# A change to a kernel

A Trainium2 kernel in raw Bass. Each change is traced through the code before it is run; then its result is given, and at the end why.

## The inputs

From the reference program:

~~~python
kernel_name = 'mk_dlrm_tower_d1_rec_r8_44a446'
~~~

The reference program's inputs, by name, type and shape:

~~~text
r_bottom_mlp_out: float32 [512, 128]
ids: int32 [512, 27]
tbl_0: float32 [1250, 128]
tbl_1: float32 [125000, 128]
tbl_2: float32 [12500, 128]
tbl_3: float32 [12500, 128]
tbl_4: float32 [1250, 128]
tbl_5: float32 [1250, 128]
tbl_6: float32 [1000, 128]
tbl_7: float32 [1250, 128]
tbl_8: float32 [1250, 128]
tbl_9: float32 [12500, 128]
tbl_10: float32 [12500, 128]
tbl_11: float32 [1000, 128]
tbl_12: float32 [12500, 128]
tbl_13: float32 [1000, 128]
tbl_14: float32 [1000, 128]
tbl_15: float32 [1250, 128]
tbl_16: float32 [1250, 128]
tbl_17: float32 [1000, 128]
tbl_18: float32 [1250, 128]
tbl_19: float32 [1250, 128]
tbl_20: float32 [12500, 128]
tbl_21: float32 [1000, 128]
tbl_22: float32 [12500, 128]
tbl_23: float32 [1250, 128]
tbl_24: float32 [12500, 128]
tbl_25: float32 [1250, 128]
tbl_26: float32 [1000, 128]
W_top1: float32 [607, 512]
b_top1: float32 [512]
W_top2: float32 [512, 256]
b_top2: float32 [256]
W_top3: float32 [256, 1]
~~~

## The kernel

This version passes the check below.

~~~python
from contextlib import ExitStack
import concourse.bass as bass
from concourse import mybir
F32 = mybir.dt.float32
F32R = mybir.dt.float32r
I32 = mybir.dt.int32
ALU = mybir.AluOpType
ACT = mybir.ActivationFunctionType
P = 128
QUAD = 32
NQ = P // QUAD
FG = 4
HOT_MOST = 6
def runs(features):
    found = []
    for f in features:
        if found and found[-1][0] + found[-1][1] == f:
            found[-1][1] += 1
        else:
            found.append([f, 1])
    return [tuple(r) for r in found]
def build_dlrm(nc, bottom_in, ids_in, tables, W1_in, b1_in, W2_in, b2_in, W3_in, out):
    B, F = ids_in.shape
    D = bottom_in.shape[1]
    H1, H2 = W1_in.shape[1], W2_in.shape[1]
    TILES = B // P
    LAST = TILES - 1
    M1, M2 = H1 // P, H2 // P
    NPAIR = F * (F - 1) // 2
    COLS = F - 1
    JB = -(-COLS // NQ)
    NVEC = M1 + 2 * M2
    SMALL = [f for f in range(F) if tables[f].shape[0] <= 8 * P]
    HOT = SMALL[-HOT_MOST:]
    NH = len(HOT)
    VH = tables[HOT[0]].shape[0]
    KT = -(-VH // P)
    VP = VH // KT
    assert VP * KT == VH and all(tables[f].shape[0] == VH for f in HOT)
    GROUPS = [list(range(f, min(f + FG, a + n))) for a, n in runs([f for f in range(F) if f not in HOT])
              for f in range(a, a + n, FG)]
    GROUPS[-1:] = [GROUPS[-1][:-1], GROUPS[-1][-1:]]
    NG = len(GROUPS)
    AFTER_GRAM, MID_LAYER1, LATE_LAYER1, AFTER_LAYER1, MID_LAYER2 = (
        range(0, 1), range(1, 2), range(2, 3), range(3, NG - 2), range(NG - 2, NG))
    NBANK = [len(range(k, NG, 2)) for k in range(2)]
    def first_tile_groups(h):
        return range(2 * h, min(2 * h + 2, NG)) if h < NH - 1 else range(min(2 * h, NG), NG)
    CHUNK = 8
    CHUNKS = QUAD // CHUNK
    GW = P
    assert M1 == 4 and M2 == 2 and D == P and B % P == 0 and F <= QUAD and W1_in.shape[0] == 2 * D + NPAIR
    assert NQ * COLS <= GW
    with ExitStack() as ctx:
        def sb(name, shape, dt=F32):
            return ctx.enter_context(nc.sbuf_tensor(name, shape, dt))
        def psum(name, shape):
            return ctx.enter_context(nc.psum_tensor(name, shape, F32))
        def sem(name):
            return ctx.enter_context(nc.semaphore(name))
        ids = sb("ids", [P, (TILES + 1) * F], I32)
        ids_now = sb("ids_now", [P, F], I32)
        ids_float = sb("ids_float", [P, TILES, F])
        idsT = sb("idsT", [F, TILES * P], F32R)
        pick = sb("pick", [F, NH, P], F32R)
        hot_ids = sb("hot_ids", [P, NH, TILES * P])
        row_ints = sb("row_ints", [P, KT], I32)
        row_number = sb("row_number", [P, KT])
        table_raw = sb("table_raw", [P, 2, KT * D])
        table_hi = sb("table_hi", [P, 2, KT * D], F32R)
        table_lo = sb("table_lo", [P, 2, KT * D], F32R)
        onehot = sb("onehot", [P, 2, KT, TILES * P], F32R)
        found = sb("found", [P, NH, TILES * P])
        rows = sb("rows", [P, F - NH, D])
        embed = sb("embed", [P, QUAD, NQ, QUAD])
        pairs = sb("pairs", [P, JB, P])
        bottom = sb("bottom", [P, TILES, D])
        bottomT = sb("bottomT", [P, TILES * P])
        ident = sb("ident", [P, P])
        w_pairs = sb("w_pairs", [P, JB, H1])
        w_bot = sb("w_bot", [P, 2, H1])
        w_bottom = sb("w_bottom", [P, H1])
        w2 = sb("w2", [P, M1, H2])
        vec_rows = sb("vec_rows", [NVEC, P])
        vecs = sb("vecs", [P, NVEC])
        b1, b2, w3 = vecs[:, 0:M1], vecs[:, M1:M1 + M2], vecs[:, M1 + M2:]
        h1 = sb("h1", [P, M1, P])
        h2 = sb("h2", [P, M2, P])
        y = sb("y", [1, B])
        turned = [psum(f"turned{k}", [P, FG, P]) for k in range(2)]
        gram = [psum(f"gram{k}", [P, CHUNK * GW]) for k in range(2)]
        h1_ps = [psum(f"h1_ps{k}", [P, 4 * P]) for k in range(2)]
        y_ps = gram[1][0:1, 4 * P:5 * P]
        bottom_ps, idsT_ps, vecs_ps = h1_ps[0], h1_ps[1], turned[0][:, 0, 0:NVEC]
        found_ps = [gram[k][:, 0:TILES * P] for k in range(2)]
        hot_ids_ps = [gram[k][:, 4 * P:4 * P + TILES * P] for k in range(2)]
        ids_loaded = sem("ids_loaded")
        bottom_loaded = sem("bottom_loaded")
        w_bot_loaded = sem("w_bot_loaded")
        w_pairs_loaded = sem("w_pairs_loaded")
        w2_loaded = sem("w2_loaded")
        vecs_loaded = sem("vecs_loaded")
        table_loaded = [sem(f"table_loaded{h}") for h in range(NH)]
        gathered = [sem(f"gathered{f}") for f in range(F)]
        ids_padded = sem("ids_padded")
        ids_staged = sem("ids_staged")
        group_started = sem("group_started")
        w_zeroed = sem("w_zeroed")
        ident_zeroed = sem("ident_zeroed")
        ident_ready = sem("ident_ready")
        rows_counted = sem("rows_counted")
        zeros_set = sem("zeros_set")
        ids_floated = sem("ids_floated")
        row_number_set = sem("row_number_set")
        idsT_turned = sem("idsT_turned")
        idsT_ready = sem("idsT_ready")
        pick_ready = sem("pick_ready")
        hot_ids_spread = sem("hot_ids_spread")
        hot_ids_ready = sem("hot_ids_ready")
        table_hi_ready = sem("table_hi_ready")
        table_split = sem("table_split")
        onehot_ready = sem("onehot_ready")
        hot_summed = sem("hot_summed")
        found_ready = sem("found_ready")
        w_bottom_ready = sem("w_bottom_ready")
        bottom_turned = sem("bottom_turned")
        bottomT_ready = sem("bottomT_ready")
        vecs_turned = sem("vecs_turned")
        vecs_ready = sem("vecs_ready")
        group_turned = sem("group_turned")
        bank_copied = [sem(f"bank{k}_copied") for k in range(2)]
        hot_by_act = sem("hot_by_act")
        gram_ready = sem("gram_ready")
        pairs_by_dve = sem("pairs_by_dve")
        pairs_by_act = sem("pairs_by_act")
        h1_summed = sem("h1_summed")
        h1_by_dve = sem("h1_by_dve")
        h1_by_act = sem("h1_by_act")
        h2_summed = sem("h2_summed")
        h2_by_dve = sem("h2_by_dve")
        h2_by_act = sem("h2_by_act")
        y_summed = sem("y_summed")
        gram_free = sem("gram_free")
        y_ready = sem("y_ready")
        y_stored = sem("y_stored")
        block = ctx.enter_context(nc.Block())
        cold_slot = {f: k for k, f in enumerate(f for g in GROUPS for f in g)}
        def h1_part(m):
            k = 0 if m == M1 - 1 else m // (M1 // 2)
            c = M1 // 2 if m == M1 - 1 else m % (M1 // 2)
            return h1_ps[k][:, c * P:(c + 1) * P]
        def h2_half(m):
            return gram[m // (M2 // 2)][:, (m % (M2 // 2)) * P:(m % (M2 // 2) + 1) * P]
        def copy_group(copy, g):
            f, n = GROUPS[g][0], len(GROUPS[g])
            return copy(embed[:, :, :, f:f + n].rearrange("d g q f -> d q g f"),
                        turned[g % 2][:, 0:n, :].rearrange("d f (q g) -> d q g f", q=NQ))
        def copy_pairs(copy, c, quarters):
            for q in quarters:
                own = gram[c % 2][q * QUAD:(q + 1) * QUAD, :].rearrange("i (g c) -> i c g", c=GW)
                s0 = q * QUAD + c * CHUNK
                for lane in range(NQ):
                    n = len(range(lane, COLS, NQ))
                    first = q * COLS + lane
                    last = copy(pairs[lane * QUAD:(lane + 1) * QUAD, 0:n, s0:s0 + CHUNK],
                                own[:, first:first + NQ * (n - 1) + 1:NQ, :])
            return last
        @block.sync
        def _(sp):
            sp.dma_start(ids[:, 0:TILES * F], ids_in.rearrange("(p t) f -> p (t f)", t=TILES)).then_inc(ids_loaded, 16)
            def load_table(h):
                src = tables[HOT[h]].rearrange("(p k) d -> p (k d)", k=KT)
                for a, b in ((0, VP // 16 * 16), (VP // 16 * 16, VP)):
                    sp.dma_start(table_raw[a:b, h % 2, :], src[a:b, :]).then_inc(table_loaded[h], 16)
            load_table(0)
            sp.dma_start(bottom[:, :, :], bottom_in.rearrange("(p t) d -> p t d", t=TILES)).then_inc(bottom_loaded, 16)
            load_table(1)
            sp.dma_start(vec_rows[0:M1, :], b1_in.rearrange("(m p) -> m p", p=P)).then_inc(vecs_loaded, 16)
            sp.dma_start(vec_rows[M1:M1 + M2, :], b2_in.rearrange("(m p) -> m p", p=P)).then_inc(vecs_loaded, 16)
            sp.dma_start(vec_rows[M1 + M2:, :], W3_in.rearrange("(m p) o -> m (p o)", p=P)).then_inc(vecs_loaded, 16)
            sp.wait_ge(w_zeroed, 2)
            for h in range(2, NH):
                sp.wait_ge(table_split, h - 1)
                load_table(h)
                for j in range(h - 1, F, NH - 2):
                    lane, jb = (j - 1) % NQ, (j - 1) // NQ
                    r0 = D + j * (j - 1) // 2
                    sp.dma_start(w_pairs[lane * QUAD:lane * QUAD + j, jb, :],
                                 W1_in[r0:r0 + j, :]).then_inc(w_pairs_loaded, 16)
            sp.dma_start(w_bot[:, 0, :], W1_in[0:D, :]).then_inc(w_bot_loaded, 16)
            sp.dma_start(w_bot[:, 1, :], W1_in[D + NPAIR:, :]).then_inc(w_bot_loaded, 16)
            sp.dma_start(w2[:, :, :], W2_in.rearrange("(m p) n -> p m n", p=P)).then_inc(w2_loaded, 16)
            sp.wait_ge(y_ready, TILES)
            sp.dma_start(out.rearrange("b o -> o b"), y[:, :]).then_inc(y_stored, 16)
            sp.wait_ge(y_stored, 16)
        @block.gpsimd
        def _(pool):
            pool.memset(ident[:, :], 0.0).then_inc(ident_zeroed, 1)
            pool.wait_ge(ident_zeroed, 1)
            pool.affine_select(out=ident[:, :], in_=ident[:, :], compare_op=ALU.not_equal, fill=1.0,
                               base=0, pattern=[[-1, P]], channel_multiplier=1).then_inc(ident_ready, 1)
            pool.iota(row_ints[:, :], [[1, KT]], 0, KT).then_inc(rows_counted, 1)
            pool.memset(w_pairs[:, 2:, :], 0.0).then_inc(w_zeroed, 1)
            with pool.Fori(0, TILES) as t:
                for n, group in enumerate(GROUPS):
                    pool.wait_ge(ids_staged, t * NG + n + 1)
                    pool.sem_inc(group_started, 1)
                    for f in group:
                        pool.indirect_dma_start(
                            out=rows[:, cold_slot[f], :], out_offset=None, in_=tables[f],
                            in_offset=bass.IndirectOffsetOnAxis(ap=ids_now[:, f:f + 1], axis=0),
                        ).then_inc(gathered[f], 16)
        @block.tensor
        def _(pe):
            pe.wait_ge(ident_ready, 1)
            pe.wait_ge(ids_floated, 1)
            for t in range(TILES):
                last = pe.transpose(idsT_ps[0:F, t * P:(t + 1) * P], ids_float[:, t, :], ident[:, :])
            last.then_inc(idsT_turned, 1)
            pe.wait_ge(idsT_ready, 1)
            pe.wait_ge(pick_ready, 1)
            def spread_ids(h):
                if h >= 2:
                    pe.wait_ge(hot_ids_ready, h - 1)
                pe.matmul(hot_ids_ps[h % 2], pick[:, h, :], idsT[:, :], start=True, stop=True).then_inc(hot_ids_spread, 1)
            spread_ids(0)
            spread_ids(1)
            def turn_bottom():
                pe.wait_ge(bottom_loaded, 16)
                for t in range(TILES):
                    last = pe.transpose(bottom_ps[:, t * P:(t + 1) * P], bottom[:, t, :], ident[:, :])
                last.then_inc(bottom_turned, 1)
            def turn_vecs():
                pe.wait_ge(vecs_loaded, 48)
                pe.transpose(vecs_ps, vec_rows[:, :], ident[0:NVEC, 0:NVEC]).then_inc(vecs_turned, 1)
                pe.wait_ge(vecs_ready, 1)
            def turn(t, groups, first=False):
                for g in groups or ():
                    if not (first and g < 2):
                        pe.wait_ge(bank_copied[g % 2], t * NBANK[g % 2] + g // 2)
                    for k, f in enumerate(GROUPS[g]):
                        pe.wait_ge(gathered[f], (t + 1) * 16)
                        last = pe.transpose(turned[g % 2][:, k, :], rows[:, cold_slot[f], :], ident[:, :])
                    last.then_inc(group_turned, 1)
            def look_up(h):
                pe.wait_ge(table_split, h + 1)
                if h >= 2:
                    pe.wait_ge(found_ready, h - 1)
                for kt in range(KT):
                    pe.wait_ge(onehot_ready, h * KT + kt + 1)
                    for part in (table_hi, table_lo):
                        last = pe.matmul(found_ps[h % 2], part[0:VP, h % 2, kt * D:(kt + 1) * D],
                                         onehot[0:VP, h % 2, kt, :], start=(kt == 0 and part is table_hi),
                                         stop=(kt == KT - 1 and part is table_lo))
                last.then_inc(hot_summed, 1)
            def grams(t):
                pe.wait_ge(hot_by_act, t + 1)
                for k in range(2):
                    pe.wait_ge(bank_copied[k], (t + 1) * NBANK[k])
                pe.wait_ge(gram_free, t + 1)
                for c in range(CHUNKS):
                    if c >= 2:
                        pe.wait_ge(pairs_by_dve, t * CHUNKS + c - 1)
                        pe.wait_ge(pairs_by_act, t * CHUNKS + c - 1)
                    for g in range(CHUNK):
                        four = embed[:, c * CHUNK + g, :, :]
                        last = pe.matmul(gram[c % 2][:, g * GW:g * GW + NQ * COLS],
                                         four, four[:, :, 1:F], start=True, stop=True)
                    last.then_inc(gram_ready, 1)
            def layer1_bottom(t):
                for m in range(M1):
                    pe.matmul(h1_part(m), w_bottom[:, m * P:(m + 1) * P], bottomT[:, bass.ds(t * P, P)],
                              start=(m % (M1 // 2) == 0), stop=False, skip_group_check=True)
            def layer1_pairs(m):
                for jb in range(JB):
                    last = pe.matmul(h1_part(m), w_pairs[:, jb, m * P:(m + 1) * P], pairs[:, jb, :],
                                     start=False, stop=(jb == JB - 1), skip_group_check=True)
                last.then_inc(h1_summed, 1)
            def layer2(m, ks):
                for k in ks:
                    last = pe.matmul(h2_half(m), w2[:, k, m * P:(m + 1) * P], h1[:, k, :],
                                     start=(k == 0), stop=(k == M1 - 1))
                return last
            def layer3(t):
                pe.wait_ge(h2_by_dve, t + 1)
                pe.wait_ge(h2_by_act, t + 1)
                for k in range(M2):
                    last = pe.matmul(y_ps, w3[:, k:k + 1], h2[:, k, :], start=(k == 0), stop=(k == M2 - 1))
                last.then_inc(y_summed, 1)
            def tile(t, turns):
                grams(t)
                turn(t + 1, turns and AFTER_GRAM)
                layer1_bottom(t)
                pe.wait_ge(pairs_by_dve, (t + 1) * CHUNKS)
                pe.wait_ge(pairs_by_act, (t + 1) * CHUNKS)
                layer1_pairs(0)
                layer1_pairs(1)
                turn(t + 1, turns and MID_LAYER1)
                layer1_pairs(2)
                turn(t + 1, turns and LATE_LAYER1)
                pe.wait_ge(h1_by_dve, 3 * t + 2)
                layer1_pairs(3)
                turn(t + 1, turns and AFTER_LAYER1)
                pe.wait_ge(h1_by_act, t + 1)
                layer2(0, range(M1 - 1))
                pe.wait_ge(h1_by_dve, 3 * t + 3)
                layer2(0, range(M1 - 1, M1)).then_inc(h2_summed, 1)
                turn(t + 1, turns and MID_LAYER2)
                layer2(1, range(M1)).then_inc(h2_summed, 1)
                layer3(t)
            turn_bottom()
            for h in range(NH):
                if h + 2 < NH:
                    spread_ids(h + 2)
                look_up(h)
                if h == 0:
                    turn_vecs()
                turn(0, first_tile_groups(h), True)
            pe.wait_ge(bottomT_ready, 1)
            pe.wait_ge(zeros_set, 2)
            pe.wait_ge(w_bottom_ready, 1)
            pe.wait_ge(w_pairs_loaded, 16 * COLS)
            pe.wait_ge(w2_loaded, 16)
            with pe.Fori(0, LAST) as t:
                tile(t, True)
            tile(LAST, False)
        @block.vector
        def _(dve):
            def stage_ids(t, n):
                f, count = GROUPS[n][0], len(GROUPS[n])
                dve.tensor_copy(ids_now[:, f:f + count], ids[:, bass.ds(t * F + f, count)]).then_inc(ids_staged, 1)
            def split_table(h):
                dve.wait_ge(table_hi_ready, h + 1)
                if h >= 2:
                    dve.wait_ge(hot_summed, h - 1)
                dve.tensor_tensor(table_lo[0:VP, h % 2, :], table_raw[0:VP, h % 2, :], table_hi[0:VP, h % 2, :],
                                  ALU.subtract).then_inc(table_split, 1)
            def make_onehot(h):
                dve.wait_ge(hot_ids_ready, h + 1)
                for kt in range(KT):
                    dve.tensor_scalar(onehot[0:VP, h % 2, kt, :], hot_ids[0:VP, h, :],
                                      row_number[0:VP, kt:kt + 1], None, ALU.is_equal).then_inc(onehot_ready, 1)
            def groups(t, which, copy=True):
                for g in which or ():
                    dve.wait_ge(group_turned, t * NG + g + 1)
                    stage_ids(t + 1, g)
                    if copy and g % 2 == 0:
                        copy_group(dve.tensor_copy, g).then_inc(bank_copied[0], 1)
            def relu1(t, ms):
                for m in ms:
                    dve.wait_ge(h1_summed, M1 * t + max(m + 1, 2))
                    dve.tensor_scalar(h1[:, m, :], h1_part(m), b1[:, m:m + 1], 0.0, ALU.add, ALU.max).then_inc(h1_by_dve, 1)
            def relu2(t):
                dve.wait_ge(h2_summed, t * M2 + 1)
                for m in range(M2 // 2):
                    last = dve.tensor_scalar(h2[:, m, :], h2_half(m), b2[:, m:m + 1], 0.0, ALU.add, ALU.max)
                last.then_inc(h2_by_dve, 1)
            dve.memset(ids[:, TILES * F:], 0).then_inc(ids_padded, 1)
            dve.memset(w_pairs[:, 0:2, :], 0.0).then_inc(w_zeroed, 1)
            dve.memset(embed[:, :, :, F:QUAD], 0.0).then_inc(zeros_set, 1)
            dve.memset(pairs[:, JB - 1, :], 0.0).then_inc(zeros_set, 1)
            dve.wait_ge(rows_counted, 1)
            dve.tensor_copy(row_number[:, :], row_ints[:, :]).then_inc(row_number_set, 1)
            dve.wait_ge(ids_padded, 1)
            dve.wait_ge(ids_loaded, 16)
            stage_ids(0, 0)
            dve.tensor_copy(ids_float[:, :, :].rearrange("p t f -> p (t f)"), ids[:, 0:TILES * F]).then_inc(ids_floated, 1)
            for n in range(1, NG):
                stage_ids(0, n)
            dve.wait_ge(idsT_turned, 1)
            dve.tensor_copy(idsT[:, :], idsT_ps[0:F, :]).then_inc(idsT_ready, 1)
            dve.wait_ge(row_number_set, 1)
            for h in range(NH):
                split_table(h)
                make_onehot(h)
                if h == 0:
                    dve.wait_ge(zeros_set, 2)
                else:
                    groups(0, first_tile_groups(h - 1), False)
            groups(0, first_tile_groups(NH - 1), False)
            dve.wait_ge(w_bot_loaded, 32)
            dve.tensor_tensor(w_bottom[:, :], w_bot[:, 0, :], w_bot[:, 1, :], ALU.add).then_inc(w_bottom_ready, 1)
            dve.wait_ge(vecs_ready, 1)
            def tile(t, turns):
                for c in range(CHUNKS):
                    dve.wait_ge(gram_ready, t * CHUNKS + c + 1)
                    copy_pairs(dve.tensor_copy, c, range(NQ // 2)).then_inc(pairs_by_dve, 1)
                groups(t + 1, turns and AFTER_GRAM)
                relu1(t, (0, 1))
                groups(t + 1, turns and MID_LAYER1)
                groups(t + 1, turns and LATE_LAYER1)
                relu1(t, (3,))
                groups(t + 1, turns and AFTER_LAYER1)
                relu2(t)
                groups(t + 1, turns and MID_LAYER2)
            with dve.Fori(0, LAST) as t:
                tile(t, True)
            tile(LAST, False)
        @block.scalar
        def _(act):
            def groups(t, which, alone=False):
                for g in which or ():
                    if alone or g % 2 == 1:
                        act.wait_ge(group_turned, t * NG + g + 1)
                        copy_group(act.copy, g).then_inc(bank_copied[g % 2], 1)
            def copy_hot(t, features):
                for f, n in runs(features):
                    h = HOT.index(f)
                    last = act.copy(embed[:, :, :, f:f + n].rearrange("d g q f -> d f q g"),
                                    found[:, h:h + n, bass.ds(t * P, P)].rearrange("d f (q g) -> d f q g", q=NQ))
                return last
            def relu1(t):
                act.wait_ge(h1_summed, M1 * t + 3)
                act.activation(h1[:, 2, :], h1_part(2), ACT.Relu, bias=b1[:, 2:3]).then_inc(h1_by_act, 1)
            def relu2(t):
                act.wait_ge(h2_summed, t * M2 + 2)
                for m in range(M2 // 2, M2):
                    last = act.activation(h2[:, m, :], h2_half(m), ACT.Relu, bias=b2[:, m:m + 1])
                last.then_inc(h2_by_act, 1)
            def take_y(t):
                act.wait_ge(y_summed, t + 1)
                act.copy(y[0:1, bass.ds(t, P, TILES)], y_ps).then_inc(y_ready, 1)
                act.wait_ge(y_ready, t + 1)
                act.sem_inc(gram_free, 1)
            act.wait_ge(ident_ready, 1)
            for h, f in enumerate(HOT):
                last = act.copy(pick[:, h, :], ident[0:F, f:f + 1].broadcast_to([F, P]))
            last.then_inc(pick_ready, 1)
            def take_ids(h):
                act.wait_ge(hot_ids_spread, h + 1)
                act.copy(hot_ids[:, h, :], hot_ids_ps[h % 2]).then_inc(hot_ids_ready, 1)
            def take_hi(h):
                act.wait_ge(table_loaded[h], 32)
                act.copy(table_hi[0:VP, h % 2, :], table_raw[0:VP, h % 2, :]).then_inc(table_hi_ready, 1)
            take_hi(0)
            take_ids(0)
            take_ids(1)
            take_hi(1)
            act.wait_ge(zeros_set, 2)
            for h in range(NH):
                if h + 2 < NH:
                    take_ids(h + 2)
                act.wait_ge(hot_summed, h + 1)
                act.copy(found[:, h, :], found_ps[h % 2]).then_inc(found_ready, 1)
                if h == 0:
                    act.wait_ge(vecs_turned, 1)
                    act.copy(vecs[:, :], vecs_ps).then_inc(vecs_ready, 1)
                    act.wait_ge(bottom_turned, 1)
                    act.copy(bottomT[:, :], bottom_ps[:, :]).then_inc(bottomT_ready, 1)
                if h + 2 < NH:
                    take_hi(h + 2)
                if h > 0:
                    act.wait_ge(found_ready, h)
                    copy_hot(0, HOT[h - 1:h])
                groups(0, first_tile_groups(h), True)
            act.wait_ge(vecs_ready, 1)
            act.wait_ge(found_ready, NH)
            act.sem_inc(gram_free, 1)
            def tile(t, turns):
                for c in range(CHUNKS):
                    act.wait_ge(gram_ready, t * CHUNKS + c + 1)
                    copy_pairs(act.copy, c, range(NQ // 2, NQ)).then_inc(pairs_by_act, 1)
                groups(t + 1, turns and AFTER_GRAM)
                if turns:
                    copy_hot(t + 1, HOT).then_inc(hot_by_act, 1)
                groups(t + 1, turns and MID_LAYER1)
                relu1(t)
                groups(t + 1, turns and LATE_LAYER1)
                groups(t + 1, turns and AFTER_LAYER1)
                relu2(t)
                groups(t + 1, turns and MID_LAYER2)
                take_y(t)
            copy_hot(0, HOT[-1:]).then_inc(hot_by_act, 1)
            with act.Fori(0, LAST) as t:
                tile(t, True)
            tile(LAST, False)
def kernel(**inputs):
    import numpy as np
    import concourse.bacc as bacc
    from concourse.bass_utils import run_bass_kernel_spmd as run
    F = inputs["ids"].shape[1]
    names = (["r_bottom_mlp_out", "ids"] + [f"tbl_{f}" for f in range(F)]
             + ["W_top1", "b_top1", "W_top2", "b_top2", "W_top3"])
    nc = bacc.Bacc("TRN2", target_bir_lowering=False, num_devices=1)
    arrays, aps = {}, {}
    for name in names:
        a = np.ascontiguousarray(inputs[name])
        arrays[f"in_{name}"] = a
        aps[name] = nc.dram_tensor(f"in_{name}", a.shape, mybir.dt.from_np(a.dtype), kind="ExternalInput").ap()
    out = nc.dram_tensor("out_y", (inputs["ids"].shape[0], 1), F32, kind="ExternalOutput").ap()
    build_dlrm(nc, aps["r_bottom_mlp_out"], aps["ids"], [aps[f"tbl_{f}"] for f in range(F)],
               aps["W_top1"], aps["b_top1"], aps["W_top2"], aps["b_top2"], aps["W_top3"], out)
    return run(nc, [arrays], core_ids=[0]).results[0]["out_y"]
~~~

## The check

Each version is built for the chip and then run in the instruction-level simulator with its race detector on. The run must end, and the outputs must be finite and agree with the reference within bounds. A version can fail by a data race, a semaphore race, a deadlock, NaN or inf, wrong values, a read of memory that it has not written, or a refusal by the build. The simulator fills memory that was never written with NaN and refuses most reads of bytes that still belong to an earlier tile. The race detector takes semaphore waits and drains, with what follows from them, as order. Queue order serves between TensorE's matmuls and transposes, except in the row-tile case below; on another engine it does not order a compute instruction's write after an earlier compute instruction's read, whatever the distance. It also counts as data races, when nothing orders them, two engines on one PSUM bank and 32-partition quadrant, reads included; two matmuls from different row tiles of one tiling mode into one bank and quadrant; and two Pool instructions in which different Q7 cores both read or both write the same 16 partitions, the cores being counted from each operand's start partition. A wait on an engine's compute instruction covers its earlier compute instructions. Most reads of SBUF or PSUM bytes last written under another tensor's name are refused, padding included.

## Change 1, to the kernel above

~~~diff
--- before.py
+++ after.py
@@ -48,6 +48,7 @@
         return range(2 * h, min(2 * h + 2, NG)) if h < NH - 1 else range(min(2 * h, NG), NG)
     CHUNK = 8
     CHUNKS = QUAD // CHUNK
+    EARLY, LATE = range(0, 2), range(2, CHUNKS)
     GW = P
     assert M1 == 4 and M2 == 2 and D == P and B % P == 0 and F <= QUAD and W1_in.shape[0] == 2 * D + NPAIR
     assert NQ * COLS <= GW
@@ -90,7 +91,7 @@
         turned = [psum(f"turned{k}", [P, FG, P]) for k in range(2)]
         gram = [psum(f"gram{k}", [P, CHUNK * GW]) for k in range(2)]
         h1_ps = [psum(f"h1_ps{k}", [P, 4 * P]) for k in range(2)]
-        y_ps = gram[1][0:1, 4 * P:5 * P]
+        y_ps = h1_ps[1][0:1, P:2 * P]
         bottom_ps, idsT_ps, vecs_ps = h1_ps[0], h1_ps[1], turned[0][:, 0, 0:NVEC]
         found_ps = [gram[k][:, 0:TILES * P] for k in range(2)]
         hot_ids_ps = [gram[k][:, 4 * P:4 * P + TILES * P] for k in range(2)]
@@ -130,6 +131,7 @@
         group_turned = sem("group_turned")
         bank_copied = [sem(f"bank{k}_copied") for k in range(2)]
         hot_by_act = sem("hot_by_act")
+        hot_by_dve = sem("hot_by_dve")
         gram_ready = sem("gram_ready")
         pairs_by_dve = sem("pairs_by_dve")
         pairs_by_act = sem("pairs_by_act")
@@ -140,7 +142,6 @@
         h2_by_dve = sem("h2_by_dve")
         h2_by_act = sem("h2_by_act")
         y_summed = sem("y_summed")
-        gram_free = sem("gram_free")
         y_ready = sem("y_ready")
         y_stored = sem("y_stored")
         block = ctx.enter_context(nc.Block())
@@ -200,7 +201,7 @@
             pool.affine_select(out=ident[:, :], in_=ident[:, :], compare_op=ALU.not_equal, fill=1.0,
                                base=0, pattern=[[-1, P]], channel_multiplier=1).then_inc(ident_ready, 1)
             pool.iota(row_ints[:, :], [[1, KT]], 0, KT).then_inc(rows_counted, 1)
-            pool.memset(w_pairs[:, 2:, :], 0.0).then_inc(w_zeroed, 1)
+            pool.memset(w_pairs[:, 3:, :], 0.0).then_inc(w_zeroed, 1)
             with pool.Fori(0, TILES) as t:
                 for n, group in enumerate(GROUPS):
                     pool.wait_ge(ids_staged, t * NG + n + 1)
@@ -213,10 +214,15 @@
         @block.tensor
         def _(pe):
             pe.wait_ge(ident_ready, 1)
+            def warm_up(n):
+                for _ in range(n):
+                    pe.transpose(turned[1][:, 0, :], ident[:, :], ident[:, :])
+            warm_up(9)
             pe.wait_ge(ids_floated, 1)
             for t in range(TILES):
                 last = pe.transpose(idsT_ps[0:F, t * P:(t + 1) * P], ids_float[:, t, :], ident[:, :])
             last.then_inc(idsT_turned, 1)
+            warm_up(4)
             pe.wait_ge(idsT_ready, 1)
             pe.wait_ge(pick_ready, 1)
             def spread_ids(h):
@@ -253,12 +259,8 @@
                                          onehot[0:VP, h % 2, kt, :], start=(kt == 0 and part is table_hi),
                                          stop=(kt == KT - 1 and part is table_lo))
                 last.then_inc(hot_summed, 1)
-            def grams(t):
-                pe.wait_ge(hot_by_act, t + 1)
-                for k in range(2):
-                    pe.wait_ge(bank_copied[k], (t + 1) * NBANK[k])
-                pe.wait_ge(gram_free, t + 1)
-                for c in range(CHUNKS):
+            def grams(t, chunks):
+                for c in chunks:
                     if c >= 2:
                         pe.wait_ge(pairs_by_dve, t * CHUNKS + c - 1)
                         pe.wait_ge(pairs_by_act, t * CHUNKS + c - 1)
@@ -282,14 +284,14 @@
                                      start=(k == 0), stop=(k == M1 - 1))
                 return last
             def layer3(t):
-                pe.wait_ge(h2_by_dve, t + 1)
-                pe.wait_ge(h2_by_act, t + 1)
                 for k in range(M2):
+                    pe.wait_ge(h2_by_act if k else h2_by_dve, t + 1)
                     last = pe.matmul(y_ps, w3[:, k:k + 1], h2[:, k, :], start=(k == 0), stop=(k == M2 - 1))
                 last.then_inc(y_summed, 1)
             def tile(t, turns):
-                grams(t)
+                grams(t, LATE)
                 turn(t + 1, turns and AFTER_GRAM)
+                pe.wait_ge(y_ready, t)
                 layer1_bottom(t)
                 pe.wait_ge(pairs_by_dve, (t + 1) * CHUNKS)
                 pe.wait_ge(pairs_by_act, (t + 1) * CHUNKS)
@@ -307,6 +309,14 @@
                 layer2(0, range(M1 - 1, M1)).then_inc(h2_summed, 1)
                 turn(t + 1, turns and MID_LAYER2)
                 layer2(1, range(M1)).then_inc(h2_summed, 1)
+                if turns:
+                    pe.wait_ge(hot_by_act, t + 2)
+                    for k in range(2):
+                        pe.wait_ge(bank_copied[k], (t + 2) * NBANK[k])
+                    pe.wait_ge(h2_by_dve, t + 1)
+                    grams(t + 1, EARLY[:1])
+                    pe.wait_ge(h2_by_act, t + 1)
+                    grams(t + 1, EARLY[1:])
                 layer3(t)
             turn_bottom()
             for h in range(NH):
@@ -321,6 +331,14 @@
             pe.wait_ge(w_bottom_ready, 1)
             pe.wait_ge(w_pairs_loaded, 16 * COLS)
             pe.wait_ge(w2_loaded, 16)
+            pe.wait_ge(hot_by_act, 1)
+            pe.wait_ge(hot_by_dve, 1)
+            for k in range(2):
+                pe.wait_ge(bank_copied[k], NBANK[k])
+            pe.wait_ge(found_ready, NH - 1)
+            grams(0, EARLY[:1])
+            pe.wait_ge(found_ready, NH)
+            grams(0, EARLY[1:])
             with pe.Fori(0, LAST) as t:
                 tile(t, True)
             tile(LAST, False)
@@ -356,9 +374,7 @@
                     last = dve.tensor_scalar(h2[:, m, :], h2_half(m), b2[:, m:m + 1], 0.0, ALU.add, ALU.max)
                 last.then_inc(h2_by_dve, 1)
             dve.memset(ids[:, TILES * F:], 0).then_inc(ids_padded, 1)
-            dve.memset(w_pairs[:, 0:2, :], 0.0).then_inc(w_zeroed, 1)
-            dve.memset(embed[:, :, :, F:QUAD], 0.0).then_inc(zeros_set, 1)
-            dve.memset(pairs[:, JB - 1, :], 0.0).then_inc(zeros_set, 1)
+            dve.memset(w_pairs[:, 0:3, :], 0.0).then_inc(w_zeroed, 1)
             dve.wait_ge(rows_counted, 1)
             dve.tensor_copy(row_number[:, :], row_ints[:, :]).then_inc(row_number_set, 1)
             dve.wait_ge(ids_padded, 1)
@@ -367,8 +383,10 @@
             dve.tensor_copy(ids_float[:, :, :].rearrange("p t f -> p (t f)"), ids[:, 0:TILES * F]).then_inc(ids_floated, 1)
             for n in range(1, NG):
                 stage_ids(0, n)
+            dve.memset(embed[:, :, :, F:QUAD], 0.0).then_inc(zeros_set, 1)
             dve.wait_ge(idsT_turned, 1)
             dve.tensor_copy(idsT[:, :], idsT_ps[0:F, :]).then_inc(idsT_ready, 1)
+            dve.memset(pairs[:, JB - 1, :], 0.0).then_inc(zeros_set, 1)
             dve.wait_ge(row_number_set, 1)
             for h in range(NH):
                 split_table(h)
@@ -378,6 +396,9 @@
                 else:
                     groups(0, first_tile_groups(h - 1), False)
             groups(0, first_tile_groups(NH - 1), False)
+            dve.wait_ge(hot_summed, NH)
+            dve.tensor_copy(embed[:, :, :, HOT[-1]].rearrange("d g q -> d q g"),
+                            found_ps[(NH - 1) % 2][:, 0:P].rearrange("d (q g) -> d q g", q=NQ)).then_inc(hot_by_dve, 1)
             dve.wait_ge(w_bot_loaded, 32)
             dve.tensor_tensor(w_bottom[:, :], w_bot[:, 0, :], w_bot[:, 1, :], ALU.add).then_inc(w_bottom_ready, 1)
             dve.wait_ge(vecs_ready, 1)
@@ -420,8 +441,6 @@
             def take_y(t):
                 act.wait_ge(y_summed, t + 1)
                 act.copy(y[0:1, bass.ds(t, P, TILES)], y_ps).then_inc(y_ready, 1)
-                act.wait_ge(y_ready, t + 1)
-                act.sem_inc(gram_free, 1)
             act.wait_ge(ident_ready, 1)
             for h, f in enumerate(HOT):
                 last = act.copy(pick[:, h, :], ident[0:F, f:f + 1].broadcast_to([F, P]))
@@ -440,7 +459,14 @@
             for h in range(NH):
                 if h + 2 < NH:
                     take_ids(h + 2)
+                if h > 0:
+                    act.wait_ge(found_ready, h)
+                    last = copy_hot(0, HOT[h - 1:h])
+                    if h == NH - 1:
+                        last.then_inc(hot_by_act, 1)
                 act.wait_ge(hot_summed, h + 1)
+                if h == NH - 1:
+                    act.wait_ge(hot_by_dve, 1)
                 act.copy(found[:, h, :], found_ps[h % 2]).then_inc(found_ready, 1)
                 if h == 0:
                     act.wait_ge(vecs_turned, 1)
@@ -449,17 +475,15 @@
                     act.copy(bottomT[:, :], bottom_ps[:, :]).then_inc(bottomT_ready, 1)
                 if h + 2 < NH:
                     take_hi(h + 2)
-                if h > 0:
-                    act.wait_ge(found_ready, h)
-                    copy_hot(0, HOT[h - 1:h])
                 groups(0, first_tile_groups(h), True)
             act.wait_ge(vecs_ready, 1)
             act.wait_ge(found_ready, NH)
-            act.sem_inc(gram_free, 1)
-            def tile(t, turns):
-                for c in range(CHUNKS):
+            def take_pairs(t, chunks):
+                for c in chunks:
                     act.wait_ge(gram_ready, t * CHUNKS + c + 1)
                     copy_pairs(act.copy, c, range(NQ // 2, NQ)).then_inc(pairs_by_act, 1)
+            def tile(t, turns):
+                take_pairs(t, LATE)
                 groups(t + 1, turns and AFTER_GRAM)
                 if turns:
                     copy_hot(t + 1, HOT).then_inc(hot_by_act, 1)
@@ -469,8 +493,9 @@
                 groups(t + 1, turns and AFTER_LAYER1)
                 relu2(t)
                 groups(t + 1, turns and MID_LAYER2)
+                take_pairs(t + 1, turns and EARLY or ())
                 take_y(t)
-            copy_hot(0, HOT[-1:]).then_inc(hot_by_act, 1)
+            take_pairs(0, EARLY)
             with act.Fori(0, LAST) as t:
                 tile(t, True)
             tile(LAST, False)
~~~

### Trace

1. Hunks in order.
 - `EARLY`/`LATE` split the four gram chunks.
 - `y_ps` moves from `gram[1]` to `h1_ps[1][0:1, P:2P]`.
 - `hot_by_dve` is added; `gram_free` goes.
 - Pool zeroes `w_pairs[:, 3:]` and DVE `[:, 0:3]`.
 - PE gains `warm_up` into `turned[1]`.
 - `grams(t, chunks)` loses its leading waits; `layer3` waits per k; PE `tile` gains a `y_ready` wait and issues the next tile's early chunks.
 - The PE prologue issues `grams(0, EARLY)`.
 - DVE moves two memsets and copies the last hot feature into `embed`.
 - ACT drops the `gram_free` lines, moves `copy_hot` earlier, waits on `hot_by_dve`, and splits `take_pairs`.

2. Sizes. `act.copy(bottomT[:, :], bottom_ps[:, :])` reads 512 columns into TILES*P, so TILES=4 and LAST=3. PSUM holds `turned` 2 banks, `gram` 4, `h1_ps` 2, which is 8, unchanged. `h1_part`: m=0,1,3 lie in `h1_ps[0]`, and m=2 in `h1_ps[1]` columns 0:128. `y_ps` takes columns 128:256 of that second bank, disjoint from m=2.

3. Does y's `start=True` destroy a partial sum? The Trainium skill's PSUM page says a first matmul clears written bits of the whole bank on its quadrant. `layer3(t)` comes after `pe.wait_ge(h1_by_act, t + 1)`, so group m=2 is complete and read. The next `layer1_bottom` has start true for m=2 and resets the bits. Conversely, that write must follow ACT's read of y: tile t waits `y_ready >= t`, that is 0, 1, 2, 3, and `take_y(t-1)` supplies the t-th increment. The bank hazard closes both ways.

4. Was `act.wait_ge(y_ready, t+1)` needed? Each `take_y` writes distinct strided elements of `y`; SP waits `y_ready >= 4` before its DMA, and all increments come from ACT. Nothing reads earlier, so the removal is harmless.

5. `w_pairs`: Pool's 3: and DVE's 0:3 cover all, `w_zeroed` still totals 2, and SP waits 2.

6. `warm_up`: `ident` is ready by `ident_ready`, and the output [128,128] is fp32 in one bank. Nobody reads `turned[1]` before `group_turned` for group 1, which PE issues later over the same area; PE queue order serves. `vecs_ps` is in `turned[0]`. No other engine is in that bank.

7. Moved memsets. Is `zeros_set >= 2` reached before ACT writes `embed`? ACT waits it before the h loop, after take_hi/take_ids of 0 and 1. Those need `idsT_ready`, issued before the pairs memset, and the two tables. DVE reaches the second memset needing only `idsT_turned` from PE and nothing from ACT; PE gives it after `ids_floated`. No cycle. PE also waits `zeros_set` 2 before the first gram, and DVE waits it at h=0.

8. Prologue last hot feature, with `HOT_MOST` 6, so NH=6 and h=5. DVE waits `hot_summed >= 6` and reads `gram[1][:, 0:128]`, the tile-0 columns; the target dims d,q,g match the source. ACT waits `hot_by_dve` 1 before reading the same bank for `found[:, 5, :]`, so two readers of one bank are ordered. ACT's `copy_hot(0, HOT[4])` writes another feature column. ACT later rewrites the HOT[5] column for tile 1, after the same wait. A smaller odd NH would place the last result in `gram[0]`; seven tables have 1000 rows, and the constant gives 6.

9. Can that ACT wait deadlock? DVE, before its copy, runs `groups(0, first_tile_groups(5), False)`, waiting for groups 10..NG-1 to be turned. PE would turn g=10 after `bank_copied[0] >= 5` and g=11 after `bank_copied[1] >= 5`; ACT would have copied groups 0..9 in h=0..4. Only g=12 would need ACT's copy of group 10, which sits behind `hot_by_dve`. Is NG 13 possible? F<=32 leaves at most 26 cold features in at most 7 runs; the sum of ceil(n/4) is at most floor((26+21)/4)=11, plus the split makes 12. So g reaches at most 11, and the cycle cannot form.

10. Rest of the h=5 chain: `look_up(5)` needs `found_ready >= 4`, from ACT's h=0..3 copies, and onehots that DVE makes before its copy. The `copy_hot` moved ahead of the `hot_summed` wait needs only `found_ready >= h`, already produced by iterations 0..h-1.

11. `grams(0, EARLY)`: PE waits `hot_by_act` 1 (ACT's HOT[4] copy, covering earlier ones), `hot_by_dve` 1, and both banks' counts. Chunk 0 writes `gram[0]` after `found_ready` 5, when h=4's read is over. Chunk 1 writes `gram[1]` after 6. The upper banks' hot ids were read before the onehots existed. All closed.

12. Steady state, t=0: before `grams(1, EARLY[:1])` PE needs `hot_by_act` 2, `bank_copied` 2*NBANK and `h2_by_dve` 1. `h2_half(0)` is in `gram[0]`, read by DVE; `h2_half(1)` in `gram[1]`, read by ACT, and chunk 1 waits `h2_by_act` 1. Old chunks 2 and 3 were drained by the pairs waits at 4. At t=2 the counts are 4 and 4*NBANK for tile 3. Tile 3 has turns False: ACT's expression gives `()` and PE skips the block, so its chunks 0,1 come from t=2.

13. Wait cycle at the tile edge? ACT, after `relu2`, copies its groups, then takes chunks `gram_ready` 5 and 6, then y. PE issues 5, 6 before `layer3`, needing only ACT's `relu2`. DVE copies its MID_LAYER2 groups before waiting 5. PE's chunk 2 of tile 1 waits pairs counts 5, reachable; chunk 3 waits 6. ACT's `take_y(0)` precedes its late chunks, so PE's `y_ready` 1 wait is also reachable.

14. Early reuse of `pairs` and `embed`: `gram_ready` 5 is on a PE matmul issued after all `layer1_pairs(0..3)`, so pairs writes for tile 1 follow those reads. The `embed` writes for tile 2 follow chunk 3 of tile 1, since DVE loops all four chunks and ACT takes LATE first. DVE reads quadrants 0,1 and ACT 2,3, so no shared quadrant arises.

15. `layer3`: k=0 waits DVE's half and k=1 waits ACT's; h2 is rewritten only after the next `h2_summed`, which follows in PE order.

16. Weighing: the riskiest places are `hot_by_dve` inside ACT's prologue, closed by the group bound of 12, and y sharing the m=2 bank, closed by `pe.wait_ge(y_ready, t)`. No fault is left; the forecast is that this version passes.

Verdict before the run: it passes the check (chance of passing: 90 in 100).

### Result

The version passed the check.

## Why change 1 passed

A near version failed with a data race:

~~~text
PsumBankConflict: PSUM bank conflict (core 0): Activation READ(gram1) and the earlier DVE READ(gram1) both use PSUM bank 4, partitions 0-31, and nothing orders them: the earlier instruction is DVE instruction #78 and engine Activation is only synchronized with DVE instructions through #77.
Prior Instruction I-849 : DVE TensorCopy wait:S[hot_summed]>=6 out=[dt.float32@embed_set+26:[[4096, 128], [32, 4], [128, 32]]] in=[dt.float32@gram1_set:[[1024, 128], [1, 128]]]  update:S[hot_by_dve]++1
Current Instruction I-1127 : ACT TensorCopy wait:S[hot_summed]>=6 out=[dt.float32@found_set+2560:[[3072, 128], [1, 512]]] in=[dt.float32@gram1_set:[[1024, 128], [1, 512]]]  update:S[found_ready]++1
~~~

From that version to this one:

~~~diff
--- before.py
+++ after.py
@@ -292,4 +292,5 @@
                 grams(t, LATE)
                 turn(t + 1, turns and AFTER_GRAM)
+                pe.wait_ge(y_ready, t)
                 layer1_bottom(t)
                 pe.wait_ge(pairs_by_dve, (t + 1) * CHUNKS)
@@ -465,4 +466,6 @@
                         last.then_inc(hot_by_act, 1)
                 act.wait_ge(hot_summed, h + 1)
+                if h == NH - 1:
+                    act.wait_ge(hot_by_dve, 1)
                 act.copy(found[:, h, :], found_ps[h % 2]).then_inc(found_ready, 1)
                 if h == 0:
~~~

It most easily could have broken at the last hot feature of the first tile. `found_ps[(NH - 1) % 2]` is `gram[1][:, 0:512]`. DVE now copies columns 0:128 of it into `embed`, and ACT copies all 512 into `found`. Both are released by `hot_summed` reaching 6, so that semaphore orders each after PE but neither after the other.

The line that separates them is `act.wait_ge(hot_by_dve, 1)`, placed under `if h == NH - 1` before ACT's copy. The increment is attached to the DVE copy itself, so it marks that copy's completion.

The near version lacks this wait. Its message names the pair: I-849, the DVE copy that updates `hot_by_dve`, and I-1127, the ACT copy. Both carry `wait:S[hot_summed]>=6`, and ACT is synchronized with DVE only through #77 while the copy is #78.

The deciding rule is in the message and the stated check: two engines on one PSUM bank and 32-partition quadrant conflict, reads included. The Trainium skill's page "PSUM — Partial Sum Buffer" agrees, with ScalarE-read against VectorE-read measured as a collision.

On a chip. No chip run of this version is shown, and a pass in the simulator leaves that open.

The trace in hindsight. The forecast was right, and step 8 decided it: "ACT waits `hot_by_dve` 1 before reading the same bank", two readers of one bank ordered. The near run confirms that this wait is needed. Step 9 also recounts correctly: (26+21)/4 gives at most 11 groups, the split makes at most 12, so g reaches at most 11 and the added wait closes no cycle. Step 8 took the bank from `HOT_MOST` 6; the message's `hot_summed` 6 and `gram1` confirm it. The run settles the deadlock doubts of steps 7, 9 and 13 in the simulator. One clause of step 13 is false: chunks 5 and 6 do not need "only ACT's `relu2`". As step 12 lists, PE also waits there for `hot_by_act`, both `bank_copied` counts and `h2_by_dve`; ACT and DVE issue those copies before their waits for `gram_ready` 5, so step 13's conclusion stands.

To carry over. When a change adds a second engine's read of a PSUM result in the same bank and 32-partition quadrant, check that the two readers are ordered with each other and not only after the matmul, then check that the added wait closes no cycle through the work queued before the increment.
